# A change to a kernel

A Trainium2 kernel in raw Bass. Each change is traced through the code before it is run; then its result is given, and at the end why.

## The inputs

From the reference program:

~~~python
kernel_name = 'mk_early_fusion_d1_tok_img1024_r4_9833e4'
~~~

The reference program's inputs, by name, type and shape:

~~~text
x: float32 [32, 3, 96, 96]
txt: float32 [32, 32, 256]
L0_tok_W: float32 [768, 256]
L0_tok_b: float32 [256]
L0_tok_cls_token: float32 [1, 1, 256]
L0_tok_pos_embedding: float32 [1, 37, 256]
L0_tok_gamma: float32 [256]
L0_tok_beta: float32 [256]
L0_attn_Wq: float32 [256, 1024]
L0_attn_Wk: float32 [256, 1024]
L0_attn_Wv: float32 [256, 1024]
L0_attn_Wo: float32 [1024, 256]
L0_attn_rel_bias_table: float32 [32, 16]
L0_ffn_gate_w: float32 [256, 8]
L0_ffn_Wu: float32 [8, 256, 64]
L0_ffn_Wv: float32 [8, 256, 64]
L0_ffn_Wo: float32 [8, 64, 256]
~~~

## The kernel

This version passes the check below. Parts that the changes do not touch are left out, as marked.

~~~python
from contextlib import ExitStack
import numpy as np
import concourse.bass as bass
from concourse import mybir
F32 = mybir.dt.float32
F32R = mybir.dt.float32r
ALU = mybir.AluOpType
ACT = mybir.ActivationFunctionType
AX = mybir.AxisListType
P = 128
BATCH, CHAN, IMG, PATCH = 32, 3, 96, 16
SIDE = IMG // PATCH
NPATCH = SIDE * SIDE
NTOK = NPATCH + 1
NTXT = 32
S = NTOK + NTXT
SP = S + 1
D = 256
KD = D // P
PDIM = CHAN * PATCH * PATCH
KT = PDIM // P
HEADS, DH = 16, 64
PAIRS = HEADS // 2
HALF = PAIRS // 2
GB = 4
GROUPS = BATCH // GB
COLS = GB * SP
PCOLS = GB * NPATCH
E, R = 8, 64
FT = E * R // P
SLOTS = 2 * PAIRS
NREL = 2 * S - 1
BUCKETS = 32
EPS = 1e-5
SCALE = DH ** -0.5
PIECE = 768
# ... lines 37 to 55 stand in the diff
    }.get(n, [])
def projections(n):
    if n % 2 == 1:
        return [("q", (n + 5) // 2), ("k", (n + 5) // 2)]
    return [("vback", (n + 2) // 2), ("vT", (n + 4) // 2)]
def exists(g, off):
    return not isinstance(g, int) or 0 <= g + off < GROUPS
def slot_jobs(g, n):
    off = {"F": 1, "A": 0, "B": -1}
    fill = [(k, i) for side, k, i in fillers(n) if exists(g, off[side])]
    proj = [(k, p) for k, p in projections(n) if exists(g, p // PAIRS)]
# ... lines 67 to 86 stand in the diff
            return g * per_body + (before - per_body * (LOOP_FROM - off))
        self.number = total(at)
        self.before = total(at, bank=self.bank)
        self.sided = total(at + 1, sided=True)
def projected(g, kind, p):
    early = p < {"q": 3, "k": 3, "vT": 2, "vback": 1}[kind]
    return Job(g, kind, p + PAIRS, -1) if early else Job(g, kind, p)
def alive(g, m):
    return not isinstance(g, int) or 0 <= SLOTS * g + m < SLOTS * GROUPS
def at_least(eng, semaphore, value):
    if not isinstance(value, int) or value > 0:
        eng.wait_ge(semaphore, value)
def build(nc, xp, txt, wtok, btok, cls, pos, gamma, beta, wqkv, wo, table, gatew, wup, wdown, onehot, out):
    with ExitStack() as ctx:
        def sb(name, shape, dt=F32):
            return ctx.enter_context(nc.sbuf_tensor(name, shape, dt))
        def pb(name, banks):
            return ctx.enter_context(nc.psum_tensor(name, [P, banks, 512], F32))
        def sem(name):
            return ctx.enter_context(nc.semaphore(name))
# ... lines 107 to 114 left out
        stage = sb("stage", [P, 2, PIECE])
        ident = sb("ident", [P, P])
        select = sb("select", [E, FT, P], F32R)
        earlier = sb("earlier", [P, E, E])
        minus_half = sb("minus_half", [P, GB])
        posb = sb("posb", [NTOK, D])
        gammab = sb("gammab", [NTOK, D])
        betab = sb("betab", [NTOK, D])
        gate_f = sb("gate_f", [P, KD, E])
# ... lines 124 to 130 stand in the diff
        h_res = sb("h_res", [S, GB, D])
        xn = sb("xn", [S, GB, D])
        XT = pair_of("XT", [P, KD, GB, SP])
        XB = pair_of("XB", [P, KD, GB, SP])
        ln = {k: dict(st=sb(f"st_{k}", [S, GB, 6]), mv=sb(f"mv_{k}", [S, GB, 2]), ve=sb(f"ve_{k}", [S, GB]),
# ... lines 136 to 142 stand in the diff
        sm = sb("sm", [S, 4, 4])
        rc = sb("rc", [S, 4, 4])
        PT = [sb(f"PT{i}", [S, 2, 2, 2, SP], F32R) for i in range(2)]
        ctx_a = sb("ctx_a", [P, 2, 2 * SP])
# ... lines 147 to 168 stand in the diff
        table_sb = h_mid[0:BUCKETS, 1, 0:HEADS]
        psS, psT, psC, psD = pb("psS", 2), pb("psT", 1), pb("psC", 2), pb("psD", BANKS)
        consts_loaded = sem("consts_loaded")
        masks_ready = sem("masks_ready")
        masks_made = sem("masks_made")
        piece_loaded = [sem(f"piece_loaded{i}") for i in range(2)]
        piece_hi = sem("piece_hi")
        piece_split = sem("piece_split")
        posb_ready = sem("posb_ready")
        gate_hi = sem("gate_hi")
        gate_split = sem("gate_split")
        select_ready = sem("select_ready")
        pads_zero = sem("pads_zero")
        bias_done = sem("bias_done")
        bias_ready = sem("bias_ready")
# ... lines 184 to 189 stand in the diff
        probsT_done, probsT_hi, probsT_lo = map(sem, ("probsT_done", "probsT_hi", "probsT_lo"))
        ctx_done, ctx_a_ready, ctx_summed, ctx_hi, ctx_lo = map(sem, ("ctx_done", "ctx_a_ready", "ctx_summed", "ctx_hi", "ctx_lo"))
        x_loaded, x_hi, x_split, txt_loaded, mid_loaded, res_loaded, stored = map(
            sem, ("x_loaded", "x_hi", "x_split", "txt_loaded", "mid_loaded", "res_loaded", "stored"))
        tok_gamma, tok_final = map(sem, ("tok_gamma", "tok_final"))
        ln_aggr, ln_var, ln_rstd, ln_shift, ln_out = ({k: sem(f"{nm}_{k}") for k in ln} for nm in (
            "ln_aggr", "ln_var", "ln_rstd", "ln_shift", "ln_out"))
        top2_step, logit_exp, gate_ready = map(sem, ("top2_step", "logit_exp", "gate_ready"))
        tanh_ready, s_hi, s_lo = map(sem, ("tanh_ready", "s_hi", "s_lo"))
# ... lines 199 to 204 left out
        down_pieces = [(wdown[:, i:i + 2, :], *part(Wdown, slice(i, i + 2))) for i in (0, 2)]
        pieces = tok_pieces + qkv_pieces[:4]
        for a, b in zip(wo_pieces, qkv_pieces[4:7]):
            pieces += [a, b]
        pieces += qkv_pieces[7:] + up_pieces + down_pieces
# ... lines 210 to 217 stand in the diff
            if len(shape) == 3:
                return v.rearrange("p (a b) -> p a b", a=shape[1])
            return v.rearrange("p (a b c) -> p a b c", a=shape[1], b=shape[2])
        def images(ap):
            return ap.rearrange("p (b s) -> p b s", b=GB)
# ... lines 223 to 226 left out
        def _(sp):
            def load_piece(i):
                if i >= 2:
                    sp.wait_ge(piece_split, i - 1)
                sp.dma_start(staged(i), pieces[i][0]).then_inc(piece_loaded[i % 2], 16)
            def group_of(t, first, count):
                return t[first:first + count] if isinstance(first, int) else t[bass.ds(first, count)]
            def moves(g):
                y_jobs = [Job(g, "yback", h, -1) if exists(g, -2) else None for h in range(2)]
                value = {name: v if isinstance(v, int) else sp.snap(v) for name, v in (
# ... lines 237 to 243 stand in the diff
                    sp.dma_start(x_raw[:], group_of(xp, value["x"], 1).rearrange("o p k n -> p (o k) n")).then_inc(x_loaded, 16)
                for i in early:
                    load_piece(i)
                for h, job in enumerate(y_jobs):
                    if job:
                        sp.wait_ge(taken[job.bank], value[f"y{h}"])
                        sp.dma_start(group_of(out, value[f"out{h}"], 2).rearrange("b s e -> s b e"),
                                     y[:, 2 * h:2 * h + 2, :]).then_inc(stored, 16)
                if exists(g, -1):
# ... lines 253 to 255 left out
                    sp.dma_start(h_res[:], h_mid[:]).then_inc(res_loaded, 16)
                if exists(g, 0):
                    at_least(sp, res_loaded, value["loaded"])
                    sp.wait_ge(ln_out["front"], value["group"])
                    sp.dma_start(h_mid[:], h_new[:]).then_inc(mid_loaded, 16)
                if exists(g, 1):
                    at_least(sp, mid_loaded, value["moved"])
                    sp.dma_start(h_new[NTOK:S, :, :],
                                 group_of(txt, value["txt"], GB).rearrange("b t e -> t b e")).then_inc(txt_loaded, 16)
# ... lines 265 to 283 left out
        def _(pe):
# ... lines 285 to 288 left out
            def wait_taken(*jobs, before=None):
                for job in {job.bank: job for job in jobs if not before or job.bank != before.bank}.values():
                    pe.wait_ge(taken[job.bank], job.before + 1)
            def dense(g, kind, i):
                job = Job(g, kind, i)
# ... lines 294 to 302 left out
                elif kind == "tback":
                    wait_taken(Job(g, "tok", 0), Job(g, "tok", 1), before=job)
                    for b in range(2):
                        for m in range(KD):
                            at = D * b + P * m
                            col = NTOK * (2 * i + b)
                            mm = pe.transpose(ps[0:S, at:at + P], tokT[:, m, col:col + S], ident[:, :])
                elif kind in ("xf", "xb"):
                    pe.wait_ge(ln_out["front" if kind == "xf" else "back"], g + 2 if kind == "xf" else g + 0)
                    for b in range(GB):
                        mm = pe.transpose(ps[:, SP * b:SP * b + S], xn[:, b, P * i:P * i + P], ident[0:S, 0:S])
                elif kind in ("q", "k", "vT"):
                    which = ("q", "k", "vT").index(kind)
                    if i == PAIRS and kind == "q":
                        wait_taken(Job(g, "xf", 0), Job(g, "xf", 1), before=job)
                    for k in range(KD):
                        mm = three(ps[:, 0:COLS], [w[:, i % PAIRS, which, k, :] for w in Wqkv],
                                   [x[:, k, :, :] for x in XT], k == 0, k == KD - 1)
                elif kind == "vback":
                    wait_taken(projected(g, "vT", i), before=job)
                    for b in range(GB):
# ... lines 324 to 330 stand in the diff
                elif kind in ("aback", "yback"):
                    src = "wob" if kind == "aback" else "down"
                    wait_taken(Job(g, src, 0), Job(g, src, 1), before=job)
                    for b in range(2):
                        for m in range(KD):
                            at = D * b + P * m
                            mm = pe.transpose(ps[0:S, at:at + P], aT[:, m, 2 * i + b, 0:S], ident[:, :])
                elif kind == "logit":
                    wait_taken(Job(g, "xb", 0), Job(g, "xb", 1), before=job)
                    for b in range(GB):
                        at = 2 * E * b
# ... lines 342 to 354 left out
                elif kind == "mix":
                    wait_taken(Job(g, "wT", 0), before=job)
                    pe.matmul(ps[:, 0:COLS], select[:, i, :], wT[0][:, :, :], start=True, stop=False)
                    mm = pe.matmul(ps[:, 0:COLS], select[:, i, :], wT[1][:, :, :], start=False, stop=True)
                elif kind == "down":
                    for t in range(FT):
                        if i == 0:
                            pe.wait_ge(s_lo, g * FT + (t + 1 - FT))
                        mm = three(ps[:, 0:COLS], [w[:, t, P * i:P * i + P] for w in Wdown],
                                   [x[:, t, :] for x in sT], t == 0, t == FT - 1)
                mm.then_inc(dense_done, 1)
# ... lines 366 to 372 stand in the diff
                    for h in range(2):
                        r, at = slice(DH * h, DH * h + DH), SP * b
                        mm = three(psS[0:S, h, at:at + SP], [q[r, img, 0:S] for q in Q[p % 2]],
                                   [k[r, img, :] for k in K[p % 2]], True, True)
                mm.then_inc(scores_done, 1)
            def probs_transposed(g, m):
                pe.wait_ge(probs_ready, g * SLOTS + (m + 1))
                at_least(pe, probsT_lo, g * SLOTS + m)
                for b in range(2):
                    for h in range(2):
                        at = SP * (2 * b + h)
                        mm = pe.transpose(psT[0:S, 0, at:at + S], prob[:, m % 4, 2 * h + b, :], ident[0:S, 0:S])
                mm.then_inc(probsT_done, 1)
# ... lines 386 to 392 stand in the diff
                    img = 2 * (m % 2) + b
                    pe.matmul(psC[:, b, 0:4 * SP], V[p % 2][0][:, img, :], PT[m % 2][:, b, :, :, :],
                              start=True, stop=False)
                    mm = pe.matmul(psC[:, b, 2 * SP:4 * SP], V[p % 2][1][:, img, :], PT[m % 2][:, b, 0, :, :],
                                   start=False, stop=True)
                mm.then_inc(ctx_done, 1)
            def body(g):
                static = isinstance(g, int)
                for n in range(SLOTS):
                    fill, proj = slot_jobs(g, n)
# ... lines 403 to 409 stand in the diff
                        probs_transposed(g, n)
                    for kind, i in fill[1:]:
                        dense(g, kind, i)
                    if alive(g, n - 1):
                        context(g, n - 1)
                    for kind, i in proj:
                        if static and g < 1 and kind == "q" and PAIRS * g + i < PAIRS:
                            pe.wait_ge(piece_split, qkv_index[i % PAIRS] + 1)
                        dense(g, kind, i)
            pe.wait_ge(consts_loaded, 16 * 8)
            for k in range(S):
                at = HEADS * (k % 32)
# ... lines 422 to 430 left out
            pe.wait_ge(piece_split, len(pieces))
# ... lines 432 to 438 left out
        def _(act):
            def piece(i):
                act.wait_ge(piece_loaded[i % 2], 16 * (i // 2 + 1))
                act.copy(pieces[i][1], staged(i)).then_inc(piece_hi, 1)
            def dense(g, kind, i):
                if kind in ("tback", "wob", "aback", "yback", "v", "mix"):
                    return
                job = Job(g, kind, i)
                ps = psD[:, job.bank, :]
                act.wait_ge(dense_done, job.number + 1)
                if kind == "tok":
                    if i == 1:
                        last = Job(g, "tok", 0)
                        act.wait_ge(taken[last.bank], last.before + 1)
                    act.copy(tok_a[:], ps[:, 0:PCOLS]).then_inc(side_a, 1)
# ... lines 454 to 469 stand in the diff
                    act.copy(wo_part[:, i, :], ps[:, 0:COLS]).then_inc(taken[job.bank], 1)
                elif kind == "down":
                    act.copy(aT[:, i, :, :], images(ps[:, 0:COLS])).then_inc(taken[job.bank], 1)
                elif kind == "logit":
                    act.copy(logit_a[:], images(ps[0:S, 0:2 * E * GB])[:, :, 0:E]).then_inc(side_a, 1)
                elif kind == "u":
                    if i > 0:
                        last = Job(g, "u", i - 1)
                        act.wait_ge(taken[last.bank], last.before + 1)
                    act.activation(th[:], ps[:, 0:COLS], ACT.Tanh, scale=0.5).then_inc(tanh_ready, 1)
                elif kind == "wT":
                    act.copy(wT[0][:, :, 0:S], images(ps[0:E, 0:COLS])[:, :, 0:S]).then_inc(side_a, 1)
            def normalise(g, kind, off, src):
                act.wait_ge(ln_shift[kind], g + (off + 1))
                for b in range(GB):
                    last = act.activation(xn[:, b, :], src[:, b, :], ACT.Identity,
                                          bias=ln[kind]["nm"][:, b:b + 1], scale=ln[kind]["rs"][:, b:b + 1])
                last.then_inc(ln_out[kind], 1)
            def body(g):
                static = isinstance(g, int)
                for n in range(SLOTS):
# ... lines 491 to 506 left out
                    if n == 9 and exists(g, -1):
                        act.wait_ge(top2_step, g * TOP2_STEPS + (5 - TOP2_STEPS))
                        act.activation(gate[:], gate[:], ACT.Exp).then_inc(logit_exp, 1)
                    if alive(g, n - 1):
                        m = n - 1
                        act.wait_ge(ctx_done, g * SLOTS + (m + 1))
                        at_least(act, ctx_summed, g * SLOTS + m)
                        act.copy(ctx_a[:, :, :], psC[:, :, 0:2 * SP]).then_inc(ctx_a_ready, 1)
                    for kind, i in proj:
                        dense(g, kind, i)
# ... lines 517 to 523 stand in the diff
                    if n in (11, 12) and exists(g, -1):
                        for t in range(2 * (n - 11), 2 * (n - 10)):
                            job = Job(g, "mix", t)
                            act.wait_ge(taken[job.bank], job.before + 1)
                            act.copy(sT[0][:, t, :], act_f[:, t, :]).then_inc(s_hi, 1)
                    if n % 2 == 0 and alive(g, n - 1):
# ... lines 530 to 532 left out
                        act.copy(ctxT[0][:, p, :], ctx_f[:, p % 2, :, :].rearrange("p b s -> p (b s)")).then_inc(ctx_hi, 1)
# ... lines 534 to 538 left out
            act.copy(Wgate[:, :, 0, :], gate_f[:, :, :]).then_inc(gate_hi, 1)
            act.wait_ge(masks_made, 3)
            act.copy(select[:], select_f).then_inc(select_ready, 1)
# ... lines 542 to 550 left out
        def _(dve):
            def lo_part(lo, full, hi):
                return dve.tensor_tensor(lo, full, hi.bitcast(F32), ALU.subtract)
            def piece(i):
# ... lines 555 to 561 stand in the diff
                free = taken[job.bank]
                if kind in SIDED:
                    dve.wait_ge(side_a, job.sided)
                else:
                    dve.wait_ge(dense_done, job.number + 1)
                if kind == "tok":
                    dve.tensor_tensor(images(tokT[:, i, 0:GB * NTOK])[:, :, 1:NTOK], images(ps[:, PCOLS:2 * PCOLS]), images(tok_a[:]),
                                      ALU.add).then_inc(free, 1)
                elif kind == "tback":
                    at_least(dve, mid_loaded, g * 16 + 16)
                    dve.tensor_tensor(h_new[0:NTOK, 2 * i:2 * i + 2, :], rows(ps[0:NTOK, :]),
                                      posb[:].unsqueeze(1).to_broadcast((NTOK, 2, D)), ALU.add).then_inc(free, 1)
# ... lines 574 to 587 stand in the diff
                elif kind == "aback":
                    dve.wait_ge(res_loaded, g * 16)
                    res = h_res[:, 2 * i:2 * i + 2, :]
                    dve.tensor_tensor(res, rows(ps[0:S, :]), res, ALU.add).then_inc(free, 1)
                elif kind == "yback":
                    dve.tensor_tensor(y[:, 2 * i:2 * i + 2, :], rows(ps[0:S, :]), h_res[:, 2 * i:2 * i + 2, :],
                                      ALU.add).then_inc(free, 1)
                elif kind == "logit":
                    dve.tensor_tensor(logit[:], images(ps[0:S, 0:2 * E * GB])[:, :, E:2 * E], logit_a[:],
                                      ALU.add).then_inc(free, 1)
                elif kind == "u":
                    dve.wait_ge(tanh_ready, g * FT + (i + 1 - FT))
                    dve.scalar_tensor_tensor(act_f[:, i, :], th[:], 1.0, ps[:, 0:COLS], ALU.add, ALU.mult).then_inc(free, 1)
                elif kind == "v":
                    before = Job(g, "u", i)
                    dve.wait_ge(taken[before.bank], before.before + 1)
                    dve.tensor_tensor(act_f[:, i, :], ps[:, 0:COLS], act_f[:, i, :], ALU.mult).then_inc(free, 1)
                elif kind == "wT":
# ... lines 606 to 615 stand in the diff
                last.then_inc(ln_aggr[kind], 1)
                dve.wait_ge(ln_aggr[kind], g + (off + 1))
                dve.tensor_scalar(t["ve"][0:n_rows, :], t["mv"][0:n_rows, :, 1], EPS, None, ALU.add).then_inc(ln_var[kind], 1)
            def shift_of(g, kind, off):
                t = ln[kind]
                dve.wait_ge(ln_rstd[kind], g + (off + 1))
                dve.scalar_tensor_tensor(t["nm"][:, :], t["mv"][:, :, 0], -1.0, t["rs"][:, :],
                                         ALU.mult, ALU.mult).then_inc(ln_shift[kind], 1)
            def top2(g, part_no):
                def step(k):
                    dve.wait_ge(top2_step, g * TOP2_STEPS + (k - TOP2_STEPS))
                four = (S, GB, E, E)
                if part_no == 0:
                    job = Job(g, "logit", 0)
                    dve.wait_ge(taken[job.bank], job.before + 1)
                    of_e = logit[:].unsqueeze(3).to_broadcast(four)
                    of_other = logit[:].unsqueeze(2).to_broadcast(four)
# ... lines 633 to 655 stand in the diff
                    dve.reciprocal(wrec[:], wsum[:]).then_inc(top2_step, 1)
# ... lines 657 to 670 stand in the diff
                        dve.tensor_reduce(sm[:, m % 4, :], prob[:, m % 4, :, :], AX.X, ALU.add).then_inc(sum_ready, 1)
                    for kind, i in fill[:1]:
                        dense(g, kind, i)
                    if alive(g, n + 2):
# ... lines 675 to 677 left out
                    if alive(g, n + 3):
                        m = n + 3
                        p = (m // 2) % PAIRS
                        dve.wait_ge(scores_done, g * SLOTS + (m + 1))
                        dve.tensor_tensor(
                            prob[:, m % 4, :, :].rearrange("p (h b) k -> p h b k", h=2),
# ... lines 684 to 689 stand in the diff
                        lo_part(PT[m % 2][:, :, 1, :, 0:S],
                                psT[0:S, 0, 0:4 * SP].rearrange("p (b h c) -> p b h c", b=2, h=2)[:, :, :, 0:S],
                                PT[m % 2][:, :, 0, :, 0:S]).then_inc(probsT_lo, 1)
                    if alive(g, n + 3):
                        m = n + 3
                        dve.wait_ge(scores_summed, g * SLOTS + (m + 1))
                        dve.tensor_reduce(mx[:, m % 4, :], prob[:, m % 4, :, :], AX.X, ALU.max).then_inc(max_ready, 1)
                    for kind, i in fill[1:]:
                        dense(g, kind, i)
                    if alive(g, n - 1):
# ... lines 700 to 703 left out
                        for h in range(2):
                            r = slice(DH * h, DH * h + DH)
                            last = dve.tensor_tensor(ctx_f[r, p % 2, img:img + 2, :],
                                                     psC[r, :, SP * (2 + h):SP * (3 + h)],
                                                     ctx_a[r, :, SP * h:SP * h + SP], ALU.add)
# ... lines 709 to 746 stand in the diff
            piece(1)
            dve.wait_ge(consts_loaded, 16 * 8)
            dve.tensor_tensor(posb[:], posb[:], clsb, ALU.add).then_inc(posb_ready, 1)
            dve.wait_ge(gate_hi, 1)
            lo_part(Wgate[:, :, 1, :], gate_f[:, :, :], Wgate[:, :, 0, :]).then_inc(gate_split, 1)
            dve.wait_ge(bias_done, 1)
            for c in range(3):
                lo, hi = 32 * c, min(32 * c + 32, S)
                last = dve.tensor_scalar(bias[:, :, lo:hi], (psS, psT, psC)[c][0:S, 0, 0:HEADS * (hi - lo)]
                                         .rearrange("p (k h) -> p h k", h=HEADS), 1 / SCALE, None, ALU.mult)
            last.then_inc(bias_ready, 1)
# ... lines 758 to 768 left out
        def _(pool):
            def power(g, kind, off, n_rows):
                t = ln[kind]
                pool.wait_ge(ln_var[kind], g + (off + 1))
                pool.tensor_tensor(t["rs"][0:n_rows, :], t["ve"][0:n_rows, :], minus_half[0:n_rows, :],
                                   ALU.pow).then_inc(ln_rstd[kind], 1)
            def body(g):
                for n in range(SLOTS):
                    if alive(g, n + 2):
# ... lines 778 to 780 left out
                        pool.tensor_tensor(pr, pr, mx[:, m % 4, :].unsqueeze(2).to_broadcast((S, 4, S)),
                                           ALU.subtract).then_inc(shifted, 1)
                    if alive(g, n + 1):
# ... lines 784 to 786 left out
                        pool.tensor_tensor(pr, pr, rc[:, m % 4, :].unsqueeze(2).to_broadcast((S, 4, S)),
                                           ALU.mult).then_inc(probs_ready, 1)
                    if n % 2 == 0 and alive(g, n - 1):
                        m = n - 1
                        p = (m // 2) % PAIRS
# ... lines 792 to 802 stand in the diff
                    if n == 9 and exists(g, 1):
                        power(g, "front", 1, S)
                    if n in (11, 12) and exists(g, -1):
                        for t in range(2 * (n - 11), 2 * (n - 10)):
                            pool.wait_ge(s_hi, g * FT + (t + 1 - FT))
                            pool.tensor_tensor(sT[1][:, t, :], act_f[:, t, :], sT[0][:, t, :].bitcast(F32),
                                               ALU.subtract).then_inc(s_lo, 1)
# ... lines 810 to 813 left out
            for t in (*XT, *XB, *wT, *PT, tokT):
                last = pool.memset(t[:] if t is tokT else t[:].bitcast(F32), 0.0)
            last.then_inc(pads_zero, 1)
# ... lines 817 to 872 left out
~~~

## The check

Each version is built for the chip and then run in the instruction-level simulator with its race detector on. The run must end, and the outputs must be finite and agree with the reference within bounds. A version can fail by a data race, a semaphore race, a deadlock, NaN or inf, wrong values, a read of memory that it has not written, or a refusal by the build. The simulator fills memory that was never written with NaN and refuses most reads of bytes that still belong to an earlier tile.

## Change 1, to the kernel above

~~~diff
--- before.py
+++ after.py
@@ -37,19 +37,18 @@
 TOP2_STEPS = 11
 def fillers(n):
     return {
-        0: [("B", "woa", 1)],
-        1: [("B", "wob", 0)],
-        2: [("B", "wob", 1)],
-        3: [("F", "tok", 0), ("B", "aback", 0), ("B", "aback", 1)],
+        1: [("B", "wob", 0), ("B", "wob", 1)],
+        2: [("B", "aback", 0), ("B", "aback", 1)],
+        3: [("F", "tok", 0)],
         4: [("F", "tok", 1)],
-        5: [("F", "tback", 0), ("F", "tback", 1)],
-        6: [("B", "xb", 0), ("B", "xb", 1)],
-        7: [("B", "logit", 0), ("B", "u", 0), ("B", "v", 0)],
-        8: [("B", "u", 1), ("B", "v", 1)],
-        9: [("B", "u", 2), ("B", "v", 2)],
-        10: [("B", "u", 3), ("B", "v", 3), ("B", "wT", 0)],
-        11: [("F", "xf", 0), ("F", "xf", 1), ("B", "mix", 0), ("B", "mix", 1)],
-        12: [("A", "woa", 0), ("B", "mix", 2), ("B", "mix", 3)],
+        5: [("F", "tback", 0), ("F", "tback", 1), ("B", "xb", 0), ("B", "xb", 1)],
+        6: [("B", "logit", 0), ("B", "u", 0), ("B", "v", 0)],
+        7: [("B", "u", 1), ("B", "v", 1)],
+        8: [("B", "u", 2), ("B", "v", 2)],
+        9: [("B", "u", 3), ("B", "v", 3)],
+        10: [("A", "woa", 0)],
+        11: [("F", "xf", 0), ("F", "xf", 1), ("B", "wT", 0), ("B", "mix", 0), ("B", "mix", 1)],
+        12: [("A", "woa", 1), ("B", "mix", 2), ("B", "mix", 3)],
         13: [("B", "down", 0)],
         14: [("B", "down", 1)],
         15: [("B", "yback", 0), ("B", "yback", 1)],
@@ -67,20 +66,23 @@
     return fill, proj
 def body_jobs(g):
     return [j for n in range(SLOTS) for part in slot_jobs(g, n) for j in part]
-SIDED = ("tok", "xf", "xb", "q", "k", "vback", "logit", "wT")
+SIDED = ("tok", "xf", "xb", "logit", "wT")
 BANKS = 3
 LOOP_FROM, LOOP_TO = 1, GROUPS - 1
 BODY_LIST = {g: body_jobs(g) for g in range(-1, GROUPS + 1)}
-def count_in(jobs, bank=None, sided=False):
-    return sum((bank is None or at % BANKS == bank) and (not sided or kind in SIDED) for at, (kind, _) in enumerate(jobs))
+def bank_of(jobs, at):
+    return 1 if at == len(jobs) - 1 and at % BANKS == 0 else at % BANKS
+def count_in(jobs, upto=None, bank=None, sided=False):
+    return sum((bank is None or bank_of(jobs, at) == bank) and (not sided or kind in SIDED)
+               for at, (kind, _) in enumerate(jobs[:upto]))
 class Job:
     def __init__(self, g, kind, i, off=0):
         static = isinstance(g, int)
         body = g + off if static else LOOP_FROM
         at = BODY_LIST[body].index((kind, i))
-        self.bank = at % BANKS
+        self.bank = bank_of(BODY_LIST[body], at)
         def total(upto, **which):
-            before = sum(count_in(BODY_LIST[b], **which) for b in range(-1, body)) + count_in(BODY_LIST[body][:upto], **which)
+            before = sum(count_in(BODY_LIST[b], **which) for b in range(-1, body)) + count_in(BODY_LIST[body], upto, **which)
             if static:
                 return before
             per_body = count_in(BODY_LIST[LOOP_FROM], **which)
@@ -124,7 +126,6 @@
         bias = sb("bias", [S, HEADS, S])
         x_raw = sb("x_raw", [P, KT, PCOLS])
         x_pix = sb("x_pix", [P, KT, 2, PCOLS], F32R)
-        tok_a = sb("tok_a", [P, PCOLS])
         tokT = sb("tokT", [P, KD, GB * NTOK + NTXT])
         h_new = sb("h_new", [S, GB, D])
         h_mid = sb("h_mid", [S, GB, D])
@@ -136,7 +137,10 @@
                       rs=sb(f"rs_{k}", [S, GB]), nm=sb(f"nm_{k}", [S, GB])) for k in ("tok", "front", "back")}
         Q = [pair_of(f"Q{i}", [P, GB, SP]) for i in range(2)]
         K = [pair_of(f"K{i}", [P, GB, SP]) for i in range(2)]
+        q_full = sb("q_full", [P, GB, SP])
+        k_full = sb("k_full", [P, GB, SP])
         vT = sb("vT", [P, GB, SP])
+        v_full = sb("v_full", [S, GB, P])
         V = [pair_of(f"V{i}", [S, GB, P]) for i in range(2)]
         prob = sb("prob", [S, 4, 4, S])
         mx = sb("mx", [S, 4, 4])
@@ -147,22 +151,25 @@
         ctx_f = sb("ctx_f", [P, 2, GB, SP])
         ctxT = pair_of("ctxT", [P, PAIRS, COLS])
         aT = sb("aT", [P, KD, GB, SP])
-        logit_a = sb("logit_a", [S, GB, E])
-        logit = sb("logit", [S, GB, E])
-        above = sb("above", [S, GB, E, E])
-        same = sb("same", [S, GB, E, E])
-        rank = sb("rank", [S, GB, E])
-        keep = sb("keep", [S, GB, E])
         top = sb("top", [S, GB])
         wsum = sb("wsum", [S, GB])
         wrec = sb("wrec", [S, GB])
         gate = sb("gate", [S, GB, E])
         wT = pair_of("wT", [E, GB, SP])
-        th = sb("th", [P, COLS])
         act_f = sb("act_f", [P, FT, COLS])
         sT = pair_of("sT", [P, FT, COLS])
         y = xn
-        wo_part = stage[:].rearrange("p a b -> p (a b)")[:, 0:KD * COLS].rearrange("p (k n) -> p k n", k=KD)
+        staging = stage[:].rearrange("p a b -> p (a b)")
+        at = KD * COLS
+        wo_part = staging[:, 0:at].rearrange("p (k n) -> p k n", k=KD)
+        th = staging[:, at:at + COLS]
+        at += COLS
+        above, same = (staging[0:S, i:i + GB * E * E].rearrange("p (b e f) -> p b e f", b=GB, e=E)
+                       for i in (at, at + GB * E * E))
+        at += 2 * GB * E * E
+        logit_a, logit, rank, keep = (staging[0:S, i:i + GB * E].rearrange("p (b e) -> p b e", b=GB)
+                                      for i in range(at, at + 4 * GB * E, GB * E))
+        tok_a = act_f[:, 0, 0:PCOLS]
         select_f = act_f[0:E, :, 0:P]
         clsb = h_res[0:NTOK, 0, :]
         onehot_sb = h_mid[0:BUCKETS, 0, 0:NREL]
@@ -184,6 +191,8 @@
         dense_done = sem("dense_done")
         taken = [sem(f"bank{i}_taken") for i in range(BANKS)]
         side_a = sem("side_a")
+        qk_lo = sem("qk_lo")
+        v_lo = sem("v_lo")
         scores_done, scores_summed = map(sem, ("scores_done", "scores_summed"))
         max_ready, shifted, exp_done, sum_ready, recip_ready, probs_ready = map(
             sem, ("max_ready", "shifted", "exp_done", "sum_ready", "recip_ready", "probs_ready"))
@@ -210,8 +219,8 @@
         qkv_index = [2, 3, 4, 5, 7, 9, 11, 12]
         wo_index = 8
         FIRST = 3
-        split_slot = {(-1, 2): 3, (-1, 6): 4, (-1, 9): 5, (-1, 11): 6}
-        split_slot.update({(0, n): 7 + n for n in range(len(pieces) - 7)})
+        split_slot = {(-1, 2): 3, (-1, 6): 4, (-1, 9): 5, (-1, 11): 6, (-1, 13): 7, (-1, 14): 8, (-1, 15): 9}
+        split_slot.update({(0, n): 10 + n for n in range(len(pieces) - 10)})
         def staged(i):
             shape = pieces[i][1].shape
             v = stage[:, i % 2, 0:int(np.prod(shape[1:]))]
@@ -237,7 +246,7 @@
                     ("x", g + 1), ("txt", g * GB + GB), ("out0", g * GB - 2 * GB), ("out1", g * GB + (2 - 2 * GB)),
                     ("group", g + 1), ("loaded", g * 16), ("moved", g * 16 + 16), ("stored", g * 32 - 32),
                     *((f"y{h}", job.before + 1) for h, job in enumerate(y_jobs) if job))}
-                early, late = {-1: (range(0), range(3, 7)), 0: (range(7, 9), range(9, len(pieces)))}.get(
+                early, late = {-1: (range(0), range(3, 7)), 0: (range(7, 12), range(12, len(pieces)))}.get(
                     g if isinstance(g, int) else None, (range(0), range(0)))
                 if exists(g, 1) and not (isinstance(g, int) and g < 0):
                     sp.wait_ge(x_split, value["group"])
@@ -324,7 +333,7 @@
                         mm = pe.transpose(ps[0:S, P * b:P * b + P], vT[:, b, 0:S], ident[:, :])
                 elif kind in ("woa", "wob"):
                     first = 0 if kind == "woa" else HALF
-                    pe.wait_ge(ctx_lo, g * PAIRS + (HALF if (kind, i) == ("woa", 0) else first + HALF - PAIRS))
+                    pe.wait_ge(ctx_lo, g * PAIRS + (HALF if kind == "woa" else 0))
                     for p in range(first, first + HALF):
                         mm = three(ps[:, 0:COLS], [w[:, p, P * i:P * i + P] for w in Wo],
                                    [c[:, p, :] for c in ctxT], p == first, p == first + HALF - 1)
@@ -366,7 +375,7 @@
             def scores(g, m):
                 p = m // 2
                 if m % 2 == 0:
-                    wait_taken(projected(g, "q", p), projected(g, "k", p))
+                    pe.wait_ge(qk_lo, g * 2 * PAIRS + (2 * p + 2))
                 at_least(pe, scores_summed, g * SLOTS + m)
                 for b in range(2):
                     img = 2 * (m % 2) + b
@@ -386,7 +395,7 @@
             def context(g, m):
                 p = m // 2
                 if m % 2 == 0:
-                    wait_taken(projected(g, "vback", p))
+                    pe.wait_ge(v_lo, g * PAIRS + (p + 1))
                 pe.wait_ge(probsT_lo, g * SLOTS + (m + 1))
                 at_least(pe, ctx_summed, g * SLOTS + m)
                 for b in range(2):
@@ -403,7 +412,7 @@
                     if alive(g, n + 3):
                         scores(g, n + 3)
                     for kind, i in fill[:1]:
-                        if static and (g, kind) == (0, "woa"):
+                        if static and (g, kind, i) == (0, "woa", 0):
                             pe.wait_ge(piece_split, wo_index + 1)
                         dense(g, kind, i)
                     if alive(g, n):
@@ -454,16 +463,19 @@
                 elif kind in ("xf", "xb"):
                     act.copy((XT if kind == "xf" else XB)[0][:, i, :, 0:S],
                              images(ps[:, 0:COLS])[:, :, 0:S]).then_inc(side_a, 1)
-                elif kind == "q":
+                elif kind in ("q", "k"):
+                    full, X = (q_full, Q[i % 2]) if kind == "q" else (k_full, K[i % 2])
+                    at_least(act, qk_lo, g * 2 * PAIRS + (2 * i - (kind == "q")))
+                    act.copy(full[:, :, :], images(ps[:, 0:COLS]))
                     at_least(act, scores_done, g * SLOTS + (2 * i - 2))
-                    act.copy(Q[i % 2][0][:, :, :], images(ps[:, 0:COLS])).then_inc(side_a, 1)
-                elif kind == "k":
-                    act.copy(K[i % 2][0][:, :, :], images(ps[:, 0:COLS])).then_inc(side_a, 1)
+                    act.copy(X[0][:, :, :], images(ps[:, 0:COLS])).then_inc(taken[job.bank], 1)
                 elif kind == "vT":
                     act.copy(vT[:, :, :], images(ps[:, 0:COLS])).then_inc(taken[job.bank], 1)
                 elif kind == "vback":
+                    at_least(act, v_lo, g * PAIRS + i)
+                    act.copy(v_full[:, :, :], images(ps[0:S, :]))
                     at_least(act, ctx_done, g * SLOTS + (2 * i - 2))
-                    act.copy(V[i % 2][0][:, :, :], images(ps[0:S, :])).then_inc(side_a, 1)
+                    act.copy(V[i % 2][0][:, :, :], images(ps[0:S, :])).then_inc(taken[job.bank], 1)
                 elif kind == "woa":
                     if isinstance(g, int) and g == 0 and i == 0:
                         act.wait_ge(piece_split, len(pieces))
@@ -517,7 +529,7 @@
                     if n == 0 and exists(g, 1):
                         act.wait_ge(x_loaded, g * 16 + 32)
                         act.copy(x_pix[:, :, 0, :], x_raw[:, :, :]).then_inc(x_hi, 1)
-                    if n == 5 and exists(g, -1):
+                    if n == 4 and exists(g, -1):
                         normalise(g, "back", -1, h_res)
                     if n == 10 and exists(g, 1):
                         normalise(g, "front", 1, h_new)
@@ -555,7 +567,7 @@
                 dve.wait_ge(piece_hi, i + 1)
                 lo_part(pieces[i][2], staged(i), pieces[i][1]).then_inc(piece_split, 1)
             def dense(g, kind, i):
-                if kind in ("vT", "woa", "down"):
+                if kind in ("q", "k", "vT", "vback", "woa", "down"):
                     return
                 job = Job(g, kind, i)
                 ps = psD[:, job.bank, :]
@@ -574,14 +586,8 @@
                 elif kind in ("xf", "xb"):
                     X = XT if kind == "xf" else XB
                     lo_part(X[1][:, i, :, 0:S], images(ps[:, 0:COLS])[:, :, 0:S], X[0][:, i, :, 0:S]).then_inc(free, 1)
-                elif kind == "q":
-                    lo_part(Q[i % 2][1][:, :, :], images(ps[:, 0:COLS]), Q[i % 2][0][:, :, :]).then_inc(free, 1)
-                elif kind == "k":
-                    lo_part(K[i % 2][1][:, :, :], images(ps[:, 0:COLS]), K[i % 2][0][:, :, :]).then_inc(free, 1)
-                elif kind == "vback":
-                    lo_part(V[i % 2][1][:, :, :], images(ps[0:S, :]), V[i % 2][0][:, :, :]).then_inc(free, 1)
                 elif kind == "wob":
-                    first = Job(g, "woa", 0, -1) if i == 0 else Job(g, "woa", 1)
+                    first = Job(g, "woa", i, -1)
                     dve.wait_ge(taken[first.bank], first.before + 1)
                     dve.tensor_tensor(aT[:, i, :, :], images(ps[:, 0:COLS]), images(wo_part[:, i, :]),
                                       ALU.add).then_inc(free, 1)
@@ -606,10 +612,11 @@
                     lo_part(wT[1][:, :, 0:S], images(ps[0:E, 0:COLS])[:, :, 0:S], wT[0][:, :, 0:S]).then_inc(free, 1)
                 elif kind == "mix":
                     dve.tensor_tensor(act_f[:, i, :], ps[:, 0:COLS], act_f[:, i, :], ALU.mult).then_inc(free, 1)
-            def statistics(g, kind, off, src, n_rows):
+            def row_stats(kind, src, n_rows, pair):
+                for b in (2 * pair, 2 * pair + 1):
+                    dve.bn_stats(ln[kind]["st"][0:n_rows, b, :], src[0:n_rows, b, :])
+            def variance(g, kind, off, n_rows):
                 t = ln[kind]
-                for b in range(GB):
-                    dve.bn_stats(t["st"][0:n_rows, b, :], src[0:n_rows, b, :])
                 dve.drain()
                 for b in range(GB):
                     last = dve.bn_aggr(t["mv"][0:n_rows, b, :], t["st"][0:n_rows, b, :])
@@ -633,23 +640,26 @@
                     dve.tensor_tensor(above[:], of_other, of_e, ALU.is_gt).then_inc(top2_step, 1)
                     dve.tensor_tensor(same[:], of_other, of_e, ALU.is_equal).then_inc(top2_step, 1)
                     dve.tensor_reduce(top[:], logit[:], AX.X, ALU.max).then_inc(top2_step, 1)
-                    step(2)
+                elif part_no == 1:
+                    step(3)
+                    dve.tensor_tensor(gate[:], logit[:], top[:].unsqueeze(2).to_broadcast((S, GB, E)),
+                                      ALU.subtract).then_inc(top2_step, 1)
                     dve.tensor_tensor(same[:].rearrange("p b e f -> p b (e f)"), same[:].rearrange("p b e f -> p b (e f)"),
                                       earlier[0:S].rearrange("p e f -> p (e f)").unsqueeze(1).to_broadcast((S, GB, E * E)),
                                       ALU.mult).then_inc(top2_step, 1)
-                    step(3)
-                    dve.tensor_tensor(gate[:], logit[:], top[:].unsqueeze(2).to_broadcast((S, GB, E)),
-                                      ALU.subtract).then_inc(top2_step, 1)
-                    step(4)
+                elif part_no == 2:
+                    step(5)
                     dve.tensor_tensor(above[:], above[:], same[:], ALU.add).then_inc(top2_step, 1)
+                elif part_no == 3:
                     step(6)
                     dve.tensor_reduce(rank[:], above[:], AX.X, ALU.add).then_inc(top2_step, 1)
+                elif part_no == 4:
                     step(7)
                     dve.tensor_scalar(keep[:], rank[:], 1.5, None, ALU.is_lt).then_inc(top2_step, 1)
-                else:
                     step(8)
                     dve.wait_ge(logit_exp, g + 0)
                     dve.tensor_tensor(gate[:], gate[:], keep[:], ALU.mult).then_inc(top2_step, 1)
+                else:
                     step(9)
                     dve.tensor_reduce(wsum[:], gate[:], AX.X, ALU.add).then_inc(top2_step, 1)
                     step(10)
@@ -657,14 +667,72 @@
                     step(11)
                     dve.scalar_tensor_tensor(gate[:], gate[:], 0.5, wrec[:].unsqueeze(2).to_broadcast((S, GB, E)),
                                              ALU.mult, ALU.mult).then_inc(gate_ready, 1)
+            def back_rows(g, at):
+                if at == (2, 2):
+                    last = Job(g, "aback", 1)
+                    dve.wait_ge(taken[last.bank], last.before + 1)
+                    row_stats("back", h_res, S, 0)
+                elif at == (3, 0):
+                    row_stats("back", h_res, S, 1)
+                elif at == (3, 1):
+                    variance(g, "back", -1, S)
+                elif at == (4, 1):
+                    shift_of(g, "back", -1)
+                elif at == (8, 1):
+                    top2(g, 0)
+                elif at == (9, 0):
+                    top2(g, 1)
+                elif at == (9, 1):
+                    top2(g, 2)
+                elif at == (9, 2):
+                    top2(g, 3)
+                elif at == (10, 1):
+                    top2(g, 4)
+                elif at == (10, 2):
+                    top2(g, 5)
+            def front_rows(g, at):
+                t = ln["tok"]
+                if at == (5, 2):
+                    last = Job(g, "tback", 1)
+                    dve.wait_ge(taken[last.bank], last.before + 1)
+                    row_stats("tok", h_new, NTOK, 0)
+                elif at == (6, 0):
+                    row_stats("tok", h_new, NTOK, 1)
+                elif at == (6, 1):
+                    variance(g, "tok", 1, NTOK)
+                elif at in ((6, 2), (7, 0)):
+                    for b in (0, 1) if at == (6, 2) else (2, 3):
+                        last = dve.scalar_tensor_tensor(h_new[0:NTOK, b, :], h_new[0:NTOK, b, :],
+                                                        t["mv"][0:NTOK, b, 0:1], gammab[:], ALU.subtract, ALU.mult)
+                    last.then_inc(tok_gamma, 1)
+                elif at in ((7, 2), (8, 0)):
+                    if at == (7, 2):
+                        dve.wait_ge(ln_rstd["tok"], g + 2)
+                        dve.wait_ge(tok_gamma, g * 2 + 4)
+                    for b in (0, 1) if at == (7, 2) else (2, 3):
+                        last = dve.scalar_tensor_tensor(h_new[0:NTOK, b, :], h_new[0:NTOK, b, :],
+                                                        t["rs"][0:NTOK, b:b + 1], betab[:], ALU.mult, ALU.add)
+                    last.then_inc(tok_final, 1)
+                elif at == (8, 2):
+                    dve.wait_ge(tok_final, g * 2 + 4)
+                    dve.wait_ge(txt_loaded, g * 16 + 32)
+                    row_stats("front", h_new, S, 0)
+                elif at == (9, 0):
+                    row_stats("front", h_new, S, 1)
+                elif at == (9, 1):
+                    variance(g, "front", 1, S)
+                elif at == (10, 0):
+                    shift_of(g, "front", 1)
+            def rows_work(g, at):
+                if exists(g, -1):
+                    back_rows(g, at)
+                if exists(g, 1):
+                    front_rows(g, at)
             def body(g):
                 static = isinstance(g, int)
                 for n in range(SLOTS):
                     fill, proj = slot_jobs(g, n)
-                    if n == 5 and exists(g, -1):
-                        shift_of(g, "back", -1)
-                    if n == 10 and exists(g, 1):
-                        shift_of(g, "front", 1)
+                    rows_work(g, (n, 0))
                     if alive(g, n + 2):
                         m = n + 2
                         dve.wait_ge(exp_done, g * SLOTS + (m + 1))
@@ -684,6 +752,7 @@
                             psS[0:S, :, 0:2 * SP].rearrange("p h (b k) -> p h b k", b=2)[:, :, :, 0:S],
                             bias[:, 2 * p:2 * p + 2, :].unsqueeze(2).to_broadcast((S, 2, 2, S)),
                             ALU.add).then_inc(scores_summed, 1)
+                    rows_work(g, (n, 1))
                     if alive(g, n):
                         m = n
                         dve.wait_ge(probsT_hi, g * SLOTS + (m + 1))
@@ -709,38 +778,7 @@
                         last.then_inc(ctx_summed, 1)
                     for kind, i in proj:
                         dense(g, kind, i)
-                    if exists(g, -1):
-                        if n == 3:
-                            last = Job(g, "aback", 1)
-                            dve.wait_ge(taken[last.bank], last.before + 1)
-                            statistics(g, "back", -1, h_res, S)
-                        if n == 8:
-                            top2(g, 0)
-                        if n == 9:
-                            top2(g, 1)
-                    if exists(g, 1):
-                        if n == 5:
-                            last = Job(g, "tback", 1)
-                            dve.wait_ge(taken[last.bank], last.before + 1)
-                            statistics(g, "tok", 1, h_new, NTOK)
-                        if n == 6:
-                            t = ln["tok"]
-                            for b in range(GB):
-                                last = dve.scalar_tensor_tensor(h_new[0:NTOK, b, :], h_new[0:NTOK, b, :],
-                                                                t["mv"][0:NTOK, b, 0:1], gammab[:], ALU.subtract, ALU.mult)
-                            last.then_inc(tok_gamma, 1)
-                        if n == 7:
-                            t = ln["tok"]
-                            dve.wait_ge(ln_rstd["tok"], g + 2)
-                            dve.wait_ge(tok_gamma, g + 2)
-                            for b in range(GB):
-                                last = dve.scalar_tensor_tensor(h_new[0:NTOK, b, :], h_new[0:NTOK, b, :],
-                                                                t["rs"][0:NTOK, b:b + 1], betab[:], ALU.mult, ALU.add)
-                            last.then_inc(tok_final, 1)
-                        if n == 8:
-                            dve.wait_ge(tok_final, g + 2)
-                            dve.wait_ge(txt_loaded, g * 16 + 32)
-                            statistics(g, "front", 1, h_new, S)
+                    rows_work(g, (n, 2))
                     if static and (g, n) in split_slot:
                         piece(split_slot[g, n])
             piece(0)
@@ -792,11 +830,19 @@
                         pool.wait_ge(ctx_hi, g * PAIRS + (m // 2 + 1))
                         pool.tensor_tensor(ctxT[1][:, p, :], ctx_f[:, p % 2, :, :].rearrange("p b s -> p (b s)"),
                                            ctxT[0][:, p, :].bitcast(F32), ALU.subtract).then_inc(ctx_lo, 1)
+                    for kind, i in slot_jobs(g, n)[1]:
+                        job = Job(g, kind, i)
+                        if kind == "vT":
+                            continue
+                        pool.wait_ge(taken[job.bank], job.before + 1)
+                        full, (hi, lo), ready = {"q": (q_full, Q[i % 2], qk_lo), "k": (k_full, K[i % 2], qk_lo),
+                                                 "vback": (v_full, V[i % 2], v_lo)}[kind]
+                        pool.tensor_tensor(lo[:], full[:], hi[:].bitcast(F32), ALU.subtract).then_inc(ready, 1)
                     if n == 1 and exists(g, 1):
                         pool.wait_ge(x_hi, g + 2)
                         pool.tensor_tensor(x_pix[:, :, 1, :], x_raw[:, :, :], x_pix[:, :, 0, :].bitcast(F32),
                                            ALU.subtract).then_inc(x_split, 1)
-                    if n == 4 and exists(g, -1):
+                    if n == 3 and exists(g, -1):
                         power(g, "back", -1, S)
                     if n == 6 and exists(g, 1):
                         power(g, "tok", 1, NTOK)
~~~

### Trace

1. Diff inventory.
- `fillers`: wob, aback, xb, logit, u, v, wT and woa move.
- `SIDED` loses q, k, vback. `bank_of` sends the last job of a list to bank 1 where its index is 0 mod 3.
- Buffers: `tok_a` aliases `act_f[:,0]`; th, above, same, logit_a, logit, rank, keep alias `stage`. New: q_full, k_full, v_full, `qk_lo`, `v_lo`.
- `split_slot` and `early`/`late`: pieces 7 to 9 are split in body -1.
- PE: new ctx_lo value for woa, qk_lo and v_lo waits, woa guard. ACT: two copies for q, k, vback; back normalise at slot 4.
- DVE: q, k, vback gone; row work cut into `rows_work`; top2 in six parts. Pool: three lo subtractions; back power at slot 3.

2. Job lists. S=69, SP=70, COLS=280. Body -1 has 15 jobs (last index 14, bank 2). Body 0 has 40 (index 39, k10, goes to bank 1). A full body has 64 (index 63, k10, bank 1). `count_in` and `self.bank` both use `bank_of` with the full list, and `upto` only cuts the enumeration. Counts and banks therefore agree for jobs with off 0.

3. Do off=-1 jobs go wrong at the first loop trip, g=1, where body 0 is shorter than the list assumed? For `Job(g,"woa",0,-1)`: index 24 in body 0 and 39 in body 1, both bank 0. Jobs from there to the end in bank 0: 5 against 8, so the wait value is 3 too small. For woa 1: indices 31 and 49, both bank 1, 4 against 6, so 2 too small. The waits are weak, never unreachable. Is wo_part still ordered? wob 0 on the DVE also waits for dense_done of its own matmul; PE has by then issued k10 of body 0, after waiting for bank 1's previous holder, vT9 (index 37), and vback1 of body 1 after bank 0's last, index 36. ACT is FIFO and wrote wo_part before those. The data is ordered. This assumes the usual own-bank wait in dense, lines left out, which `before=job` in `wait_taken` presupposes.

4. Same question for `projected(g, "vT", 1)`, that is vT9 with off -1. Body 1 index 59 is bank 2; body 0 index 37 is bank 1. At g=1 the wait names the wrong bank and covers only k9 (index 35). vback1 reads `vT`, written by vT9. k10 of body 0 is index 39, put in bank 1 by `bank_of`; its own-bank wait is for index 37, vT9 itself. PE has passed it before vback1. Later trips have a full previous body and are exact.

5. qk_lo numbering. Body -1 does q8,k8,q9,k9,q10,k10: 6 increments, pairs 0 to 2 of group 0. Every later full body gives 16. Pair p ends at `g * 2 * PAIRS + (2 * p + 2)`. At g=-1, n=13, m=16, p=8: value 2, made at slot 11. At g=1, n=1, m=4, p=2: 22, which is 6 + 16, made at slot 15 of body 0. ACT's q i waits 2i-1 (q of i-1 subtracted) and k i waits 2i: q_full and k_full are free. For i=8, g=-1 these are -1 and 0, skipped.

6. Q and K overwritten early? ACT waits `scores_done` for 2i-2, past m=2i-3, the last use of pair i-2, for k as well now. Pool writes the lo half only after `pool.wait_ge(taken[job.bank], job.before + 1)`, incremented by ACT's second copy, so both copies are done: ScalarE's queue is strict FIFO. V: `v_lo` i is vback i-1, and ctx_done 2i-2 covers pair i-2. PE's context at n=1 needs g*8+1, vback8 of the previous slot 14. Closed.

7. Can Pool's added waits form a cycle? Pool slot n waits for ACT's slot n projections, which need PE slot n. PE slot n needs probs_ready from Pool slot n-1 and qk_lo from slot n-2 or older. DVE (4,1) needs Pool's power at slot 3, behind q4 and k4 lo, which need only slot 3 work. DVE (7,2) and (10,0) need Pool slots 6 and 9. No cycle.

8. Pool operands: `full` F32, `hi.bitcast(F32)`, lo F32R, shapes [P,4,70] and [69,4,128], all SBUF. The Trainium skill's PSUM page bars GPSIMD from PSUM; none is touched. ACT copies PSUM into SBUF first.

9. Stage overlays: 560 + 280 + 512 + 128 = 1480 floats of 1536. First users: woa 0 in body 0 slot 10, after ACT's `piece_split, len(pieces)`; the others only from body 1. Is that wait satisfiable? Pieces are split by slot len-11 of body 0. The old code had slot len-8 before its wait at slot 12, so len is at most 19, and the last split is at slot 8. Closed.

10. Piece loading: SP loads 7 to 11 early in `moves(0)`, after x_split ≥ 1 from body -1 slot 1. Piece 8 waits for 7 splits (piece 6, slot 11) and is split at slot 14; piece 9 waits for piece 7 (slot 13), split at slot 15; piece 11 waits for piece 9. q4 needs 8 splits, q5 10, q6 12 (body 0 slot 1), all earlier.

11. tok_a in act_f. The previous reader is Pool's `s_lo` subtraction at slot 11; PE waits s_lo for down 0, and ACT waits for down's dense_done before the next slot 3.

12. woa waits g*8+4: pair 3 at Pool slot 8, woa at 10 and 12. wob waits g*8, all pairs of g-1, the last at slot 0. ctxT pair 0 is overwritten at slot 2 of the next body, after ACT consumed woa 1.

13. Row work. Back: stats (2,2) after aback 1's taken, (3,0), variance (3,1), power Pool 3, shift (4,1), normalise ACT 4, xb slot 5. Token: stats (5,2),(6,0), variance (6,1) with its ln_aggr wait, gamma (6,2),(7,0), then `tok_gamma, g * 2 + 4`, two increments per body, exact; tok_final likewise. Front: (8,2),(9,0),(9,1), Pool 9, (10,0), normalise 10.

14. top2 steps: above, same, top 1 to 3; gate 4, same 5 at (9,0); above 6, rank 7, keep 8, gate 9, wsum 10, wrec 11. ACT's Exp waits for 5, past gate's 4. The product waits logit_exp g. `step(k)` matches each producer. gate_ready at (10,2), wT at slot 11.

15. side_a: ACT increments only for tok, xf, xb, logit, wT; `SIDED` is the same set. bank `taken` increments come from two engines but are serialised by PE's own-bank waits.

16. Space: freed 576+1120+2048+512=4256 bytes, added 1120+1120+2048=4288; 32 bytes more, and the total cannot be formed.

17. Weighing. The riskiest access is vback1's read of `vT` at g=1, whose named wait is for the wrong bank; k10's own-bank wait on index 37 closes it. No fault found; a pass is forecast, with residual doubt on unseen lines.

Verdict before the run: it passes the check (chance of passing: 85 in 100).

### Result

The version passed the check.

## Why change 1 passed

A near version deadlocked:

~~~text
DeadlockException: Deadlock detected!
simulate(): machine quiescent with 20 timeline(s) still parked — deadlock:
  core 0 I-110: parked on SemWait { wait: SyncWait { sync_type: semaphore, id: 159, ant_name: Some("ln_out_front"), wait_mode: sem_ge_imm, wait_value: Some(2), wait_reg: None }, receive_overhead_ns: 0 }
  core 0 I-3436: parked on SemWait { wait: SyncWait { sync_type: semaphore, id: 106, ant_name: Some("piece_split"), wait_mode: sem_ge_imm, wait_value: Some(19), wait_reg: None }, receive_overhead_ns: 8 }
[cut]
~~~

From that version to this one:

~~~diff
--- before.py
+++ after.py
@@ -220,6 +220,6 @@
         wo_index = 8
         FIRST = 3
-        split_slot = {(-1, 2): 3, (-1, 6): 4, (-1, 9): 5, (-1, 11): 6}
-        split_slot.update({(0, n): 7 + n for n in range(len(pieces) - 7)})
+        split_slot = {(-1, 2): 3, (-1, 6): 4, (-1, 9): 5, (-1, 11): 6, (-1, 13): 7, (-1, 14): 8, (-1, 15): 9}
+        split_slot.update({(0, n): 10 + n for n in range(len(pieces) - 10)})
         def staged(i):
             shape = pieces[i][1].shape
@@ -247,5 +247,5 @@
                     ("group", g + 1), ("loaded", g * 16), ("moved", g * 16 + 16), ("stored", g * 32 - 32),
                     *((f"y{h}", job.before + 1) for h, job in enumerate(y_jobs) if job))}
-                early, late = {-1: (range(0), range(3, 7)), 0: (range(7, 9), range(9, len(pieces)))}.get(
+                early, late = {-1: (range(0), range(3, 7)), 0: (range(7, 12), range(12, len(pieces)))}.get(
                     g if isinstance(g, int) else None, (range(0), range(0)))
                 if exists(g, 1) and not (isinstance(g, int) and g < 0):
~~~

The place most likely to break is ACT's `act.wait_ge(piece_split, len(pieces))`, met at woa 0 of group 0. `fillers` moves that job from slot 12 to slot 10. ACT also makes the `piece_hi` that DVE's `piece` needs, so every piece must be copied by ACT before this wait.

The near version's message gives the threshold: 19. With `(0, n): 7 + n`, n runs 0 to 11, so the last two pieces, 17 and 18, belong to slots 10 and 11. Piece 18's hi copy lies behind the wait in ACT's own stream (ACT's call to `piece` in the body is left out; the slot follows from `split_slot`). `piece_split` cannot reach 19.

The `ln_out_front` wait for 2 follows. ACT's second front `normalise` stands later in slot 10, so PE's xf wait `g + 2` at g=0 or SP's group wait at g=1 (the message does not say which) never ends.

Here `10 + n` runs n = 0 to 8: piece 18 is split at slot 8, and 7, 8 and 9 in body -1. `range(7, 12)` loads pieces 9 to 11 ahead of the later waits of `moves(0)`; whether that hunk alone is needed was not run. The rule comes from the code.

On a chip. No chip run of this version is shown, and a pass in the simulator leaves that open.

The trace in hindsight. The forecast was right. Step 9 decided it: the last split at slot len-11, before the slot 10 wait; the message's 19 makes that slot 8. Step 10 closed the loading side. Step 17 named another access, vback1's read of `vT`, as riskiest; its recount holds (wait value 17 on bank 2 reaches index 35).

Step 3 assumed the own-bank wait in `dense`, and step 4 leans on it too; those lines are left out. Step 9's bound on the piece count came from the old schedule. Step 11 took the place of the loop from left-out lines, and step 16 could not form the space total. The pass settles these for the simulator and the build.

To carry over. When a job that waits for a whole preload moves to an earlier slot, recompute the slot of the last preload step, and check that the engine which waits has no share of that preload left behind the wait.
